# A change to a kernel

A Trainium2 kernel in raw Bass. Each change is traced through the code before it is run; then its result is given, and at the end why.

## The inputs

From the reference program:

~~~python
kernel_name = 'mk_gnn_resnorm_d4_gnn_r16_a76f2f'
~~~

The reference program's inputs, by name, type and shape:

~~~text
x: float32 [6250, 256]
src: int32 [100000]
dst: int32 [100000]
edge_attr_128: float32 [100000, 128]
edge_weight: float32 [100000]
L0_gnn_W: float32 [256, 256]
L0_gnn_b: float32 [256]
L1_gnn_W1: float32 [256, 256]
L1_gnn_b1: float32 [256]
L1_gnn_W2: float32 [256, 256]
L1_gnn_b2: float32 [256]
L1_gnn_eps: float32 []
L1_gnn_gamma: float32 [256]
L1_gnn_beta: float32 [256]
L2_gnn_eps: float32 [1]
L2_gnn_W1: float32 [256, 256]
L2_gnn_b1: float32 [256]
L2_gnn_g1: float32 [256]
L2_gnn_be1: float32 [256]
L2_gnn_W2: float32 [256, 256]
L2_gnn_b2: float32 [256]
L2_gnn_g2: float32 [256]
L2_gnn_be2: float32 [256]
L3_gnn_w_W: float32 [256, 256]
L3_gnn_w_b: float32 [256]
L3_gnn_ew_W: float32 [128, 256]
L3_gnn_ew_b: float32 [256]
L3_gnn_a_W: float32 [768, 1]
L3_gnn_a_b: float32 [1]
~~~

## The kernel

This version passes the check below. Parts that the changes do not touch are left out, as marked.

~~~python
from contextlib import ExitStack
import concourse.bass as bass
from concourse import mybir
P = 128
ALU = mybir.AluOpType
ACT = mybir.ActivationFunctionType
F32 = mybir.dt.float32
I32 = mybir.dt.int32
BF16 = mybir.dt.bfloat16
U8 = mybir.dt.uint8
AX_X = mybir.AxisListType.X
N_NODES = 6250
N_EDGES = 100000
D = 256
D_EDGE = 128
KC = D // P
T = -(-N_NODES // P)
LAST = N_NODES - (T - 1) * P
NPAD = T * P
COLS = 800
EP = N_EDGES // COLS
SLOPE = 0.2
LN_EPS = 1e-5
BN_EPS = 1e-5
G = 8
RG = 4
R = G * RG
# ... lines 28 to 34 left out
SC = 8
SG = 4
SITERS = COLS // (SC * SG)
EC = 4
# ... lines 39 to 48 left out
HW = D + 1
SB = 4
NB = -(-T // SB)
assert EP * COLS == N_EDGES and SB * (NB - 1) + 1 == T and NB % 2 and SITERS * SC * SG == COLS
def wait(eng, sem, n):
    if not isinstance(n, int) or n > 0:
        eng.wait_ge(sem, n)
# ... lines 56 to 60 left out
def batches(eng, body):
    body(0, 0, SB)
    body(1, 1, SB)
    with eng.Fori(1, (NB - 1) // 2) as i:
        for q in range(2):
            body(i * 2 + q, q, SB)
    body(NB - 1, 0, 1)
def staggered(eng, ahead, behind):
    def body(b, q, nt):
        ahead(b, q, nt)
        if not isinstance(b, int) or b > 0:
            behind(b - 1, 1 - q, SB)
    batches(eng, body)
    behind(NB - 1, 0, 1)
# ... lines 75 to 77 left out
def gnn_program(nc, a, out):
    with ExitStack() as ctx:
        def sb(name, shape, dt=F32):
            return ctx.enter_context(nc.sbuf_tensor(name, shape, dt))
        table = [nc.dram_tensor(f"table{i}", [NPAD, HW if i == 3 else D], F32).ap() for i in range(4)]
        rec_src = nc.dram_tensor("rec_src", [RECORDS, 4], F32).ap()
# ... lines 84 to 86 left out
        X = sb("X", [P, T, D])
        ACC = sb("ACC", [P, T * D])
        ZT = sb("ZT", [P, T * HW])
# ... lines 90 to 95 left out
        W = sb("W", [P, 2 * KC, D])
        bc = sb("bc", [P, 3, D])
        ewW = sb("ewW", [P, D])
        xT = sb("xT", [P, 2, KC, SB * P])
        z1 = sb("z1", [P, SB * D])
        ident = sb("ident", [P, P])
# ... lines 102 to 107 stand in the diff
        s1 = sb("s1", [P, T])
        s2 = sb("s2", [P, T])
        lin = sb("lin", [P, KC + 1])
        zsum = sb("zsum", [P, 2, 2, EC])
        endT = sb("endT", [P, 3, 3])
        next_key = sb("next_key", [P, 1], I32)
# ... lines 114 to 120 stand in the diff
        runmax = sb("runmax", [P, 2, 1 + G])
        corr = sb("corr", [P, 2, G])
        rsum = sb("rsum", [P, 2, G])
        ev = sb("ev", [P, G])
        bias = sb("bias", [P, 2, G])
        mv = sb("mv", [P, KC, 8])
        acc3 = ACC[:, :].rearrange("p (t w) -> p t w", w=D)
        accd = acc3[:, :, 0:D]
        ztf = ZT[:, 0:KC * NPAD].rearrange("p (k n) -> p k n", k=KC)
        ht = ZT[:, :].rearrange("p (t w) -> p t w", w=HW)
        o = T * HW - R * HW
        ring = ZT[:, o:].rearrange("p (s w) -> p s w", w=HW)
        ring_all = ZT[:, o:]
        o = 0
        logit = ZT[:, o:o + G * P].rearrange("p (s e) -> p s e", e=P)
# ... lines 136 to 157 left out
        slot_of = ZT[:, o:o + SLOTS]
        o += SLOTS
        unit_row = [ZT[:, o + i * UC * P:o + (i + 1) * UC * P].bitcast(I32).rearrange("p (c e) -> p c e", e=P)
                    for i in range(2)]
        unit_val = [ZT[:, o + i * UC * P:o + (i + 1) * UC * P].rearrange("p (c e) -> p c e", e=P)
                    for i in range(2)]
        o += 2 * UC * P
        unit_at = ZT[:, o:o + UC].bitcast(I32)
        unit_tile = ZT[:, o + UC:o + 2 * UC]
        assert o + 2 * UC <= 6 * COLS
        wsum = meta_dst[:, :, :].rearrange("p s f -> p (s f)")[:, 0:SLOTS + 1]
        flat_src = meta_src[:, :, :].rearrange("p s f -> p (s f)")
        relu_out = flat_src[:, 0:2 * EC * D].rearrange("p (q j d) -> p q j d", q=2, j=EC)
        line_out = flat_src[:, 2 * EC * D:2 * EC * (D + P)].rearrange("p (q j d) -> p q j d", q=2, j=EC)
        a_relu = bc[:, 1, :]
# ... lines 173 to 182 stand in the diff
            o = 160 + (2 * SB * 12 if n == 2 else 0)
            return cslot[:, o:o + 2 * SB * 12].rearrange("p (q j s) -> p q j s", q=2, j=SB)
        EWB, A3, B1, L2B1, G1, BE1, L2B2, G2, BE2 = range(0, 18, 2)
        EPS1, EPS2, AB = 18, 19, 20
# ... lines 187 to 189 left out
        def slot_sum(j):
            return ps[:, j // 2, (j % 2) * D:(j % 2 + 1) * D]
        def slot_done(n, j):
            return n + (2 if j % 2 == 0 and j + 1 < G else 1)
# ... lines 194 to 200 stand in the diff
          endT_psum endT_ready past_ready tile_psum tile_ready wT_psum wT_ready xT_psum
          xT_sbuf z_psum z_sbuf y_psum y_used attrT_psum attrT_sbuf ez_psum pay_ready
          scat_ready idx_ready idx_token sel_ready summed added acc_zero eps_ready
          ln_step0 ln_step1 ln_step2 ln_step3 stats_may act_may ln_step4 ln_step5
          ln_step_a ln_step_b ln_step_c rows_done acc_init scale_ready acc_scaled bn_in
# ... lines 206 to 208 left out
        sem = {n: ctx.enter_context(nc.semaphore(n)) for n in names.split()}
        gathered = [ctx.enter_context(nc.semaphore(f"gathered{i}")) for i in range(RG)]
        scattered = [ctx.enter_context(nc.semaphore(f"scattered{i}")) for i in range(SG)]
        ln_var = [ctx.enter_context(nc.semaphore(f"ln_var{i}")) for i in range(5)]
        ln_ready = [ctx.enter_context(nc.semaphore(f"ln_ready{i}")) for i in range(5)]
        ln_sqrt = [ctx.enter_context(nc.semaphore(f"ln_sqrt{i}")) for i in range(5)]
        scattered2 = [ctx.enter_context(nc.semaphore(f"scattered2_{i}")) for i in range(SG)]
        attr_in = [ctx.enter_context(nc.semaphore(f"attr_in{i}")) for i in range(AR)]
        TABLE_IN = [16 * NB * (i + 1) for i in range(4)]
        WEIGHTS = [80, 160, 192, 256]
        ZB = {1: 0, 2: NB, "2b": 2 * NB}
        YB = {0: 0, 1: NB, 3: 2 * NB}
        ESTEPS = COLS // EC
# ... lines 222 to 224 left out
        def tiles(view, b, nt):
            return view[:, b * SB:b * SB + nt] if isinstance(b, int) else view[:, bass.ds(b * SB, nt)]
# ... lines 227 to 235 left out
        def _(sp):
# ... lines 237 to 239 left out
            for into, dram in ((key[0], a["src"]), (key[1], a["dst"]), (run[0], a["edge_weight"])):
                rows = dram.rearrange("(p c) -> p c", c=COLS)
                sp.dma_start(into[0:120, :], rows[0:120, :]).then_inc(sem["keys_in"], 16)
                sp.dma_start(into[120:EP, :], rows[120:EP, :]).then_inc(sem["keys_in"], 16)
            sp.dma_start(X[:, 0:T - 1, :], a["x"][0:(T - 1) * P, :].rearrange("(t p) d -> p t d", p=P)).then_inc(sem["x_in"], 16)
            sp.dma_start(X[0:LAST, T - 1, :], a["x"][(T - 1) * P:, :]).then_inc(sem["x_in"], 16)
            sp.dma_start(W[:, 0:KC, :], a["L0_gnn_W"].rearrange("(m p) d -> p m d", p=P)).then_inc(sem["weights_in"], 16)
            sp.dma_start(bc[:, 0, :], a["L0_gnn_b"].rearrange("(a d) -> a d", a=1).to_broadcast([P, D])).then_inc(sem["weights_in"], 16)
            sp.dma_start(ewW[:, :], a["L3_gnn_ew_W"]).then_inc(sem["weights_in"], 16)
            aw = a["L3_gnn_a_W"].rearrange("n o -> (n o)")
            sp.dma_start(bc[:, 1, :], aw[2 * D:3 * D].rearrange("(a d) -> a d", a=1).to_broadcast([P, D])).then_inc(sem["weights_in"], 16)
            sp.dma_start(bc[:, 2, :], a["L3_gnn_ew_b"].rearrange("(a d) -> a d", a=1).to_broadcast([P, D])).then_inc(sem["weights_in"], 16)
            with nc.allow_non_contiguous_dma(reason="a few hundred words, once"):
# ... lines 253 to 256 left out
                for c, v in ((EPS1, a["L1_gnn_eps"]), (EPS2, a["L2_gnn_eps"]), (AB, a["L3_gnn_a_b"])):
                    sp.dma_start(col[:, c:c + 1], v.rearrange("(a d) -> a d", a=1).to_broadcast([P, 1])).then_inc(sem["cols_in"], 16)
# ... lines 259 to 261 left out
            for rows, into in ((row_src, key[0]), (row_dst, key[1])):
                sp.dma_start(rows.rearrange("r e -> (r e)").rearrange("(p c) -> p c", c=COLS), into).then_inc(sem["fill_in"], 16)
            def store0(b, q, nt):
                wait(sp, sem["y_used"], b + 1)
                rows = table[0][nodes(b, nt * P), :]
                sp.dma_start(rows.rearrange("(t p) d -> p t d", p=P),
                             z1[:, 0:nt * D].rearrange("p (t d) -> p t d", d=D)).then_inc(sem["table_in"], 16)
            batches(sp, store0)
            rows = a["edge_attr_128"].rearrange("(p c) d -> p c d", c=COLS)
            def load_attr(i):
                for u in range(ES):
                    n = i * ES + u
                    wait(sp, sem["pay_ready"], n - (AR - 1))
                    c = bass.ds(n * EC, EC)
                    sp.dma_start(attr[0:120, u % AR, :, :], rows[0:120, c, :]).then_inc(attr_in[u % AR], 16)
                    sp.dma_start(attr[120:EP, u % AR, :, :], rows[120:EP, c, :]).then_inc(attr_in[u % AR], 16)
            rounds(sp, SITERS, load_attr)
            for k in range(SG):
                sp.wait_ge(scattered[k], 16 * COLS // SG)
            rows = rec_src.rearrange("(l s) f -> l s f", l=P)
            sp.dma_start(meta_src[:, 0:HEAD, :], rows[:, 0:HEAD, :]).then_inc(sem["head_in"], 16)
            sp.dma_start(meta_src[:, HEAD:, :], rows[:, HEAD:, :]).then_inc(sem["records_in"], 16)
            with sp.If(read_order(sp) > 0):
                sp.wait_ge(sem["dst_sorted"], 1)
                for k in range(SG):
                    sp.wait_ge(scattered2[k], 16 * SC * SITERS)
                sp.dma_start(meta_dst[:, :, :], rec_dst.rearrange("(l s) f -> l s f", l=P)).then_inc(sem["records_dst"], 16)
                sp.wait_ge(sem["records_dst"], 16)
            def load_weights(w1, w2, vectors):
                for j, w in ((0, w1), (KC, w2)):
                    if w is not None:
                        sp.dma_start(W[:, j:j + KC, :], w.rearrange("(m p) d -> p m d", p=P)).then_inc(sem["weights_in"], 16)
                for j, v in enumerate(vectors):
                    sp.dma_start(bc[:, j, :], v.rearrange("(a d) -> a d", a=1).to_broadcast([P, D])).then_inc(sem["weights_in"], 16)
            def store_x(layer):
                def body(b, q, nt):
                    wait(sp, sem["rows_done"], b + ((layer - 1) * NB + 1))
# ... lines 299 to 306 stand in the diff
            load_weights(a["L3_gnn_w_W"], None, (a["L3_gnn_w_b"], aw[0:D], aw[D:2 * D]))
            def store_h(b, q, nt):
                wait(sp, sem["ht_ready"], b + 1)
                sp.dma_start(table[3][nodes(b, nt * P), :].rearrange("(t p) d -> p t d", p=P),
                             tiles(ht, b, nt)).then_inc(sem["table_in"], 16)
            batches(sp, store_h)
            def store_out(b, q, nt):
                wait(sp, sem["rows_done"], b + (3 * NB + 1))
                if nt == SB:
                    sp.dma_start(out[nodes(b, nt * P), :].rearrange("(t p) d -> p t d", p=P),
                                 tiles(X, b, nt)).then_inc(sem["stored"], 16)
                else:
                    sp.dma_start(out[b * SB * P:, :], X[0:LAST, b * SB, :]).then_inc(sem["stored"], 16)
            batches(sp, store_out)
            sp.wait_ge(sem["stored"], 16 * NB)
        @block.gpsimd
        def _(pool):
            pool.memset(ones[:, :], 1.0).then_inc(sem["consts"], 1)
# ... lines 325 to 335 left out
            pool.affine_select(out=before[:, :], in_=ones[:, :], compare_op=ALU.is_gt, fill=0.0, base=0,
                               pattern=[[1, P]], channel_multiplier=-1).then_inc(sem["ident_ready"], 1)
            record_bound = pool.to_reg(RECORDS - 1)
            node_bound = pool.to_reg(N_NODES - 1)
            row_bound = pool.to_reg(COLS - 1)
            def hold(held, before_this, ready, n):
# ... lines 342 to 347 stand in the diff
                        g = i * SG + k
                        hold("token2", g + 1, sem["scat2_ready"], g * 2 + 2)
                        for c in range(SC):
                            pool.indirect_dma_start(
                                rec_dst, bass.IndirectOffsetOnAxis(ap=sidx[:, k, c:c + 1], axis=0),
                                spay[:, k, c, 0:2], None,
                                bounds_check=record_bound, oob_is_err=False).then_inc(scattered2[k], 16)
            def scatter_src(c0, c1):
                for c in range(c0, c1):
                    if c % EC == 0:
                        pool.wait_ge(sem["pay_ready"], c // EC + 1)
                    pool.indirect_dma_start(
                        rec_src, bass.IndirectOffsetOnAxis(ap=rec_of[0][:, c:c + 1], axis=0),
                        pay_src[:, c, :], None,
                        bounds_check=record_bound, oob_is_err=False).then_inc(scattered[c % SG], 16)
# ... lines 363 to 370 left out
            def gather(layer):
                width = HW if layer == 3 else D
                ids = meta[layer]
                pool.wait_ge(sem["table_in"], TABLE_IN[layer])
                if layer == 0:
                    pool.wait_ge(sem["acc_zero"], 1)
                    pool.wait_ge(sem["head_in"], 16)
                if layer == 1:
                    pool.wait_ge(sem["dst_sorted"], 1)
                for s in range(SLOTS):
                    if layer == 0 and s == HEAD:
                        pool.wait_ge(sem["records_in"], 16)
                    wait(pool, sem["summed"], layer * SLOTS + s - R + 1)
                    pool.indirect_dma_start(
# ... lines 385 to 390 stand in the diff
            fetch_units()
            scatter_src(UNITS_AT, COLS)
            with pool.If(read_order(pool) > 0):
                pool.wait_ge(sem["idx_token"], 1)
# ... lines 395 to 402 stand in the diff
                def body(b, q, nt):
                    wait(act, sem["xT_psum"], b + (phase * NB + 1))
                    wait(act, sem[used], b + (used0 - 1))
                    for k in range(KC):
                        nc.scalar.copy(xT[:, q, k, 0:nt * P], ps[:, 2 * q + k, 0:nt * P]).then_inc(sem["xT_sbuf"], 1)
                return body
            act.wait_ge(sem["wT_psum"], 1)
            act.wait_ge(sem["weights_in"], WEIGHTS[0])
            nc.scalar.copy(W[:, KC:2 * KC, :], ps[:, 6, :].rearrange("p (k d) -> p k d", k=KC)).then_inc(sem["wT_ready"], 1)
            def rows0(b, q, nt):
                copy_xT(0, "y_psum", YB[0])(b, q, nt)
                wait(act, sem["y_psum"], b + 1)
                wait(act, sem["table_in"], b * 16)
                nc.scalar.copy(z1[:, 0:nt * D], psf[:, 512 * 4:512 * 4 + nt * D]).then_inc(sem["y_used"], 1)
            batches(act, rows0)
# ... lines 418 to 421 left out
            nc.scalar.activation(lin[:, 0:KC], col[:, A3:A3 + KC], ACT.Copy, scale=SLOPE).then_inc(sem["lin_ready"], 1)
            nc.scalar.activation(a_relu, a_relu, ACT.Copy, scale=1.0 - SLOPE).then_inc(sem["w_ready"], 1)
            act.wait_ge(sem["ew_psum"], 2)
            nc.scalar.copy(w_line, ps[:, 6, D:D + P]).then_inc(sem["w_ready"], 1)
            nc.scalar.copy(lin[:, KC:KC + 1], ps[:, 6, D + P:D + P + 1]).then_inc(sem["w_ready"], 1)
# ... lines 427 to 430 left out
            def hand_scatter(i):
                for k in range(SG):
                    wait(act, scattered2[k], i * (16 * SC))
                    c = bass.ds(i * (SG * SC) + k * SC, SC)
                    nc.scalar.copy(sidx[:, k, :], rec_of[1][:, c]).then_inc(sem["scat2_ready"], 1)
                    nc.scalar.copy(spay[:, k, :, 0:2], pay[1][:, c, :]).then_inc(sem["scat2_ready"], 1)
# ... lines 437 to 445 left out
            with act.If(read_order(act) > 0):
                act.wait_ge(sem["record_ready"], 2)
                rounds(act, SITERS, hand_scatter)
                act.wait_ge(sem["records_dst"], 16)
            def root(n):
                def body(b, q, nt):
                    wait(act, ln_var[n], b + 1)
                    nc.scalar.activation(norms(n)[:, q, 0:nt, 9], norms(n)[:, q, 0:nt, 8], ACT.Sqrt).then_inc(ln_sqrt[n], 1)
                return body
            def normalize(n):
                def body(b, q, nt):
                    wait(act, ln_ready[n], b + 1)
                    act.sem_inc(sem["act_may"], 1)
                    for j in range(nt):
                        t = b * SB + j
                        one = slice(t, t + 1) if isinstance(t, int) else bass.ds(t, 1)
                        ins = nc.scalar.activation(X[:, one, :].rearrange("p o d -> p (o d)"),
                                                   acc3[:, one, :].rearrange("p o d -> p (o d)"), ACT.Identity,
                                                   scale=norms(n)[:, q, j, 10:11], bias=norms(n)[:, q, j, 11:12])
                    ins.then_inc(sem["rows_done"], 1)
                return body
            def init_acc(layer):
                def body(b, q, nt):
                    wait(act, sem["rows_done"], b + ((layer - 1) * NB + 1))
                    act.sem_inc(sem["act_may"], 1)
                    eps = col[:, EPS1 + layer - 1:EPS1 + layer]
                    nc.scalar.activation(tiles(accd, b, nt), tiles(X[:, :, :], b, nt), ACT.Copy,
# ... lines 473 to 504 stand in the diff
                for j in range(G):
                    nc.scalar.activation(sel[:, q, j, :], other[:, j, :], ACT.Copy,
                                         scale=meta_src[:, bass.ds(c0 + j, 1), 2:3].rearrange("p o f -> p (o f)")).then_inc(sem["weighed"], 1)
                act.wait_ge(sem["weighed"], g * G + G)
# ... lines 509 to 514 left out
            def lin2(which):
                def body(b, q, nt):
                    if which == 0 and (not isinstance(b, int) or b + 1 < NB):
                        copy_xT(2, "z_psum", ZB[2])(b + 1, 1 - q, SB)
                    wait(act, sem["z_psum"], b + (ZB[2] + which * NB + 1))
                    act.sem_inc(sem["act_may"], 1)
                    bcol = (L2B1, L2B2)[which]
                    for m in range(KC):
                        nc.scalar.activation(ztf[:, m, nodes(b, nt * P)], ps[:, 4 + m, 0:nt * P], ACT.Identity,
                                             bias=col[:, bcol + m:bcol + m + 1]).then_inc(sem["z_sbuf"], 1)
# ... lines 525 to 529 left out
            def bn_relu(b, q, nt):
                for m in range(KC):
                    part = ztf[:, m, nodes(b, nt * P)]
                    nc.scalar.activation(part, part, ACT.Relu, bias=mv[:, m, 6:7],
                                         scale=mv[:, m, 5:6]).then_inc(sem["bn_applied"], 1)
# ... lines 535 to 550 left out
            def mask_logits(g):
# ... lines 552 to 554 left out
                for j in range(G):
                    nc.scalar.activation(logit[:, j, :], other[:, j, :], ACT.Identity, scale=-BIG,
                                         bias=ev[:, j:j + 1]).then_inc(sem["mask_part"], 1)
                act.wait_ge(sem["mask_part"], g * G + G)
                act.sem_inc(sem["mask_logit"], 1)
            def exponentials(g, q):
# ... lines 561 to 565 left out
                for j in range(G):
                    nc.scalar.activation(probT[:, j, :], att_bank(q)[:, j * P:(j + 1) * P], ACT.Exp,
                                         bias=bias[:, q, j:j + 1], accum_out=rsum[:, q, j:j + 1]).then_inc(sem["probT_ready"], 1)
            def copy_probs(g, q):
                wait(act, sem["p_psum"], g + 1)
                wait(act, sem["summed"], g * G + (3 * SLOTS - G))
# ... lines 572 to 582 left out
            nc.scalar.activation(ACC[:, :], ones[:, 0:1].to_broadcast([P, T * D]), ACT.Copy,
                                 scale=0.0).then_inc(sem["acc_init"], 1)
# ... lines 585 to 594 left out
            def scale(b, q, nt):
                for j in range(nt):
                    t = b * SB + j
                    one = slice(t, t + 1) if isinstance(t, int) else bass.ds(t, 1)
                    rows = acc3[:, one, :].rearrange("p o d -> p (o d)")
                    ins = nc.scalar.activation(rows, rows, ACT.Copy, scale=small[:, 1, one])
                ins.then_inc(sem["acc_scaled"], 1)
# ... lines 602 to 612 left out
        def _(pe):
# ... lines 614 to 626 left out
            def slot_tiles(n):
                pe.wait_ge(sem["past_ready"], n + 1)
                h = SLOTS // 2
                nc.tensor.matmul(ps[:, 7, 0:h], ones[0:T, :], past[0:T, 0:h], start=True, stop=True).then_inc(sem["tile_psum"], 1)
                pe.wait_ge(sem["tile_ready"], 2 * n + 1)
                nc.tensor.matmul(ps[:, 7, 0:h], ones[0:T, :], past[0:T, h:], start=True, stop=True).then_inc(sem["tile_psum"], 1)
            def turn(phase, view):
                def body(b, q, nt):
                    wait(pe, sem["xT_sbuf"], b * 2 + (2 * phase * NB - 2))
                    src = tiles(view, b, nt)
                    for k in range(KC):
# ... lines 638 to 640 left out
                    mm.then_inc(sem["xT_psum"], 1)
                return body
            def rows_out(b, nt, lhs, w0, b0, used0, bias_row=None):
                wait(pe, sem["y_used"], b + used0)
# ... lines 645 to 651 stand in the diff
                mm.then_inc(sem["y_psum"], 1)
            def columns_out(b, nt, rhs, w0, batch0):
                wait(pe, sem["z_sbuf"], b * 2 + 2 * batch0)
                for m in range(KC):
                    for k in range(KC):
                        mm = nc.tensor.matmul(ps[:, 4 + m, 0:nt * P], W[:, w0 + k, m * P:(m + 1) * P], rhs(k),
                                              start=(k == 0), stop=(k == KC - 1))
                mm.then_inc(sem["z_psum"], 1)
            pe.wait_ge(sem["weights_in"], WEIGHTS[0])
            pe.wait_ge(sem["ident_ready"], 2)
            for k in range(KC):
                for m in range(KC):
# ... lines 664 to 684 left out
            for m in range(KC):
                mm = nc.tensor.matmul(ps[:, 6, D + P:D + P + 1], col[:, EWB + m:EWB + m + 1].to_broadcast([P, P]),
                                      lin[:, m:m + 1], start=(m == 0), stop=(m == KC - 1))
            mm.then_inc(sem["ew_psum"], 1)
            pe.wait_ge(sem["y_used"], NB)
            pe.wait_ge(sem["split_ready"], 2)
# ... lines 691 to 696 left out
                mm.then_inc(sem["attrT_psum"], 1)
            def edge_z(i, u):
                q, n = u % 2, i * ES + u
                wait(pe, sem["attrT_sbuf"], n + 1)
# ... lines 701 to 707 stand in the diff
                for u in range(ES):
                    if not (last and u == ES - 1):
                        turn_attr(i, u + 1)
# ... lines 711 to 755 left out
                    nc.tensor.matmul(slot_sum(j), sel[:, k % 2, j, :], ring[:, k * G + j, 0:D],
                                     start=True, stop=True).then_inc(sem["summed"], 1)
            rounds(pe, ITERS, lambda i: aggregate(0, i))
# ... lines 759 to 764 stand in the diff
                columns_out(b, nt, lambda k: xT[:, q, k, 0:nt * P], 0, ZB[1])
# ... lines 766 to 772 stand in the diff
            pe.wait_ge(sem["weights_in"], WEIGHTS[2])
            turn(2, accd)(0, 0, SB)
            def lin2a(b, q, nt):
                if b + 1 < NB:
                    turn(2, accd)(b + 1, 1 - q, min(SB, T - (b + 1) * SB))
                wait(pe, sem["xT_sbuf"], b * 2 + (4 * NB + 2))
                columns_out(b, nt, lambda k: xT[:, q, k, 0:nt * P], 0, ZB[2])
            each_batch(lin2a)
            def lin2b(b, q, nt):
                pe.wait_ge(sem["bn_applied"], (b + 1) * KC)
                columns_out(b, nt, lambda k: ztf[:, k, nodes(b, nt * P)], KC, ZB["2b"])
            each_batch(lin2b)
            def turn_back(b, q, nt):
                pe.wait_ge(sem["bn_applied"], (NB + b + 1) * KC)
# ... lines 787 to 795 left out
            pe.wait_ge(sem["weights_in"], WEIGHTS[3])
            def node_rows(b, q, nt):
                wait(pe, sem["rows_done"], b + (2 * NB + 1))
# ... lines 799 to 839 left out
        def _(dve):
            chain = {"dve_chain": 0, "branch_chain": 0}
            linked = ["dve_chain"]
            def link(ins):
                n = linked[0]
                chain[n] += 1
                ins.then_inc(sem[n], 1)
                dve.wait_ge(sem[n], chain[n])
# ... lines 848 to 891 left out
            def rank_edges(n, which):
# ... lines 893 to 899 left out
                for b in range(T):
                    wait(dve, sem["ranked"], which * T + b - 1)
                    v.tensor_tensor_scan(run[b % 2], ones[:, 0:1].to_broadcast([P, COLS]), mask[:, b, :],
                                         small[:, 5, b:b + 1], ALU.mult, ALU.add).then_inc(sem["scanned"], 1)
# ... lines 904 to 911 left out
                v.scalar_tensor_tensor(rec_of[which], lane, float(SLOTS), slot, ALU.mult, ALU.add).then_inc(sem["record_ready"], 1)
                dve.wait_ge(sem["record_ready"], which + 1)
            def tiles_of_slots(n, into):
# ... lines 915 to 920 left out
                for j in range(2):
                    dve.wait_ge(sem["tile_psum"], 2 * n + j + 1)
                    v.tensor_scalar(into[:, j * h:(j + 1) * h], ps[:, 7, 0:h], float(T - 1), float(D), ALU.min,
                                    ALU.mult).then_inc(sem["tile_ready"], 1)
            def rows_from(bank, b, nt, into, add, signal):
                src = psf[:, 512 * bank:512 * bank + nt * D].rearrange("p (t d) -> p t d", d=D)
                v.tensor_tensor(into, src, add, ALU.add).then_inc(sem[signal], 1)
# ... lines 928 to 930 left out
            v.tensor_scalar(col[:, EPS1:EPS2 + 1], col[:, EPS1:EPS2 + 1], 1.0, None, ALU.add).then_inc(sem["eps_ready"], 1)
            dve.wait_ge(sem["weights_in"], WEIGHTS[0])
            dve.wait_ge(sem["fill_in"], FILL_IN)
            dve.wait_ge(sem["table_in"], TABLE_IN[0])
            link(v.memset(z_bias, 0.0))
            for i in range(3):
                link(v.tensor_copy(term, left[i % 2]))
# ... lines 938 to 944 stand in the diff
            dve.wait_ge(sem["w_ready"], 3)
            def edge_sums(i, u):
                q, n = u % 2, i * ES + u
                wait(dve, sem["edge_part"], n * 8)
                wait(dve, sem["ez_psum"], n + 1)
                for j in range(EC):
                    z = ps[:, 2 + 2 * q + j // 2, (j % 2) * D:(j % 2 + 1) * D]
                    v.scalar_tensor_tensor(relu_out[:, q, j, :], z, 0.0, a_relu, ALU.max, ALU.mult,
                                           accum_out=zsum[:, q, 0, j:j + 1]).then_inc(sem["edge_part"], 1)
                for j in range(EC):
                    v.scalar_tensor_tensor(line_out[:, q, j, :], attr[:, u % AR, j, :], 1.0, w_line, ALU.mult, ALU.mult,
                                           accum_out=zsum[:, q, 1, j:j + 1]).then_inc(sem["edge_part"], 1)
                wait(dve, sem["edge_part"], n * 8 + 8)
                v.scalar_tensor_tensor(pay_src[:, bass.ds(n * EC, EC), 3], zsum[:, q, 0, :], lin[:, KC:KC + 1],
                                       zsum[:, q, 1, :], ALU.add, ALU.add).then_inc(sem["pay_ready"], 1)
# ... lines 960 to 976 left out
            v.tensor_tensor(ends[:, 1, 2, :], ends[:, 1, 2, :], ends[:, 1, 1, :], ALU.subtract).then_inc(sem["ends_ready"], 1)
# ... lines 978 to 980 left out
            v.tensor_tensor(slot_of[0:T, :], slot_of[0:T, :], past[0:T, :], ALU.subtract).then_inc(sem["unit_values"], 1)
# ... lines 982 to 991 left out
            dve.wait_ge(sem["pay_ready"], ESTEPS)
# ... lines 993 to 1013 left out
                dve.wait_ge(sem["records_dst"], 16)
# ... lines 1015 to 1023 left out
                    wait(dve, sem["summed"], g * G + (layer * SLOTS - G))
# ... lines 1025 to 1042 left out
                        wait(dve, sem["summed"], slot_done(n, j))
# ... lines 1044 to 1062 left out
            def norm_steps(name, per_batch):
                done = [0]
                def step(b, ins):
                    done[0] += 1
                    ins.then_inc(sem[name], 1)
                    wait(dve, sem[name], b * per_batch + ((done[0] - 1) % per_batch + 1))
                return step
            def pass_on():
                dve.sem_inc(sem["stats_may"], 1)
            def row_stats(n, step, rows, b, q, nt):
                s = norms(n)[:, q]
                pass_on()
                for j in range(nt):
                    ins = v.bn_stats(s[:, j, 0:6], tile_of(rows, b, j))
                step(b, ins)
                pass_on()
                for j in range(nt):
                    ins = v.bn_aggr(s[:, j, 6:8], s[:, j, 0:6])
                step(b, ins)
                v.tensor_scalar(s[:, 0:nt, 8], s[:, 0:nt, 7], LN_EPS, None, ALU.add).then_inc(ln_var[n], 1)
            def one_over(n, step, b, q, nt):
                wait(dve, ln_sqrt[n], b + 1)
                if n in LN_PLACE:
                    wait(dve, sem["rows_done"], b + (LN_PLACE[n] * NB - 1))
                s = norms(n)[:, q, 0:nt]
                step(b, v.reciprocal(s[:, :, 10], s[:, :, 9]))
                if n in LN_PLACE:
                    v.scalar_tensor_tensor(s[:, :, 11], s[:, :, 6], -1.0, s[:, :, 10], ALU.mult, ALU.mult).then_inc(ln_ready[n], 1)
            def tile_of(view, b, j):
                t = b * SB + j
                one = slice(t, t + 1) if isinstance(t, int) else bass.ds(t, 1)
                return view[:, one, :].rearrange("p o d -> p (o d)")
            dve.wait_ge(sem["head_in"], 16)
            dve.wait_ge(sem["records_in"], 16)
            aggregate_all(0)
            def stats0(b, q, nt):
                row_stats(0, stats_step0, accd, b, q, nt)
            def rows_0(b, q, nt):
                one_over(0, recip_step0, b, q, nt)
            stats_step0, recip_step0 = norm_steps("ln_step0", 2), norm_steps("ln_step1", 1)
            staggered(dve, stats0, rows_0)
# ... lines 1104 to 1136 stand in the diff
                def gather_stats(b, q, nt):
                    wait(dve, sem["z_sbuf"], b * 2 + 2 * (ZB[2] + which * NB + 1))
                    n = nt * P if not isinstance(b, int) else min(nt * P, N_NODES - b * SB * P)
                    for m in range(KC):
                        v.bn_stats(stats[:, m, bass.ds(b, 1), :].rearrange("p o s -> p (o s)"),
                                   ztf[:, m, nodes(b, n)]).then_inc(sem["bn_in"], 1)
                batches(dve, gather_stats)
                dve.wait_ge(sem["bn_in"], (which + 1) * NB * KC)
                for m in range(KC):
                    link(v.bn_aggr(mv[:, m, 0:2], stats[:, m, :, :].rearrange("p b s -> p (b s)")))
                v.tensor_scalar(mv[:, :, 2], mv[:, :, 1], BN_EPS, None, ALU.add).then_inc(sem["bn_var"], 1)
                dve.wait_ge(sem["bn_sqrt"], which + 1)
                link(v.reciprocal(mv[:, :, 4], mv[:, :, 3]))
                link(v.tensor_tensor(mv[:, :, 5], mv[:, :, 4], col[:, g:g + 2], ALU.mult))
                link(v.tensor_tensor(mv[:, :, 7], mv[:, :, 0], mv[:, :, 5], ALU.mult))
                v.tensor_tensor(mv[:, :, 6], col[:, be:be + 2], mv[:, :, 7], ALU.subtract).then_inc(sem["bn_scale"], 1)
# ... lines 1153 to 1162 left out
            dve.wait_ge(sem["weights_in"], WEIGHTS[3])
            h_step = norm_steps("h_step", 2)
            def node_rows(b, q, nt):
                wait(dve, sem["y_psum"], b + (YB[3] + 1))
                h = tiles(ht, b, nt)[:, :, 0:D]
                rows_from(4, b, nt, h, over_batch(bc[:, 0, :], nt), "y_used")
                wait(dve, sem["y_used"], b + (YB[3] + 1))
                h_step(b, v.scalar_tensor_tensor(h, h, SLOPE, h, ALU.mult, ALU.max))
                for j in range(nt):
                    t = b * SB + j
                    one = slice(t, t + 1) if isinstance(t, int) else bass.ds(t, 1)
                    row = tile_of(ht[:, :, 0:D], b, j)
                    v.scalar_tensor_tensor(tile_of(accd, b, j), row, 1.0, bc[:, 1, :], ALU.mult, ALU.mult,
                                           accum_out=s1[:, one])
                    ins = v.scalar_tensor_tensor(other_out[:, 0, j, :], row, 1.0, bc[:, 2, :], ALU.mult, ALU.mult,
                                                 accum_out=s2[:, one])
                h_step(b, ins)
                v.tensor_copy(tiles(ht, b, nt)[:, :, D], s2[:, nodes_of(b, nt)]).then_inc(sem["ht_ready"], 1)
            batches(dve, node_rows)
            dve.wait_ge(sem["h_step"], 2 * NB)
            v.tensor_scalar(s1[:, :], s1[:, :], col[:, AB:AB + 1], None, ALU.add).then_inc(sem["s1_ready"], 1)
# ... lines 1184 to 1248 left out
                        wait(dve, sem["summed"], slot_done(n, j))
# ... lines 1250 to 1286 left out
            def sums(b, q, nt):
                wait(dve, sem["acc_scaled"], b + 1)
                rows = tiles(accd, b, nt)
# ... lines 1290 to 1315 left out
~~~

## The check

Each version is built for the chip and then run in the instruction-level simulator with its race detector on. The run must end, and the outputs must be finite and agree with the reference within bounds. A version can fail by a data race, a semaphore race, a deadlock, NaN or inf, wrong values, a read of memory that it has not written, or a refusal by the build. The simulator fills memory that was never written with NaN and refuses most reads of bytes that still belong to an earlier tile.

## Change 1, to the kernel above

~~~diff
--- before.py
+++ after.py
@@ -102,6 +102,8 @@
         iota = sb("iota", [P, P])
         ones = sb("ones", [P, P])
         before = sb("before", [P, P])
+        bias16 = sb("bias16", [P, 2, D], BF16)
+        ones16 = sb("ones16", [P, P], BF16)
         col = sb("col", [P, 24])
         ends = sb("ends", [P, 3, 3, T])
         small = sb("small", [P, 6, T])
@@ -114,7 +116,7 @@
         unordered = sb("unordered", [P, 2])
         seen = sb("seen", [P, 1], I32)
         sidx = sb("sidx", [P, SG, SC], I32)
-        spay = sb("spay", [P, SG, SC, 4])
+        spay = sb("spay", [P, SG, SC, 2])
         token = sb("token", [P, 1])
         lane_no = sb("lane_no", [P, 1])
         att = sb("att", [P, 5, G])
@@ -173,10 +175,10 @@
         ewT = z1[:, 0:D]
         w_line = z1[:, D:D + P]
         z_bias = z1[:, 384:640].bitcast(BF16)
-        ones16 = z1[:, 640:704].bitcast(BF16)
         term = z1[:, 704:832].bitcast(BF16)
         left = [bc[:, 2, :], relu_out[:, 0, 0, :]]
         attrT = xT[:, :, :, :].rearrange("p q k n -> p (q k) n")
+        b2_left, b2_term = ZT[:, 0:D], ZT[:, D:D + P].bitcast(BF16)
         meta = [meta_src, meta_dst, meta_src, meta_src]
         slot_tile = [tile_src, tile_dst, tile_src, tile_src]
         def norms(n):
@@ -194,7 +196,7 @@
         def att_bank(q):
             return psf[:, (4 + 2 * q) * 512:(4 + 2 * q) * 512 + G * P]
         names = """units_known units_in unit_values unit_psum dst_sorted order_known branch_chain
-          records_dst scat2_ready token2 edge_part split_ready w_ready weighed one_ready
+          records_dst split_chain bias_split n1_done g1_done p1_part p1_done scat2_ready token2 edge_part split_ready w_ready weighed one_ready
           scaled mask_part run_done weight_ready prefix_out ew_psum lin_ready consts
           ident_ready zeroed keys_in x_in fill_in records_in head_in table_in stored weights_in
           cols_in dve_chain counted prefix scanned ranked record_ready ends_ready
@@ -299,8 +301,9 @@
                     sp.dma_start(table[layer][nodes(b, nt * P), :].rearrange("(t p) d -> p t d", p=P),
                                  tiles(X, b, nt)).then_inc(sem["table_in"], 16)
                 batches(sp, body)
+            sp.wait_ge(sem["pay_ready"], ESTEPS)
+            load_weights(a["L1_gnn_W1"], a["L1_gnn_W2"], (a["L1_gnn_b2"], a["L1_gnn_gamma"], a["L1_gnn_beta"]))
             store_x(1)
-            load_weights(a["L1_gnn_W1"], a["L1_gnn_W2"], (a["L1_gnn_b2"], a["L1_gnn_gamma"], a["L1_gnn_beta"]))
             store_x(2)
             load_weights(a["L2_gnn_W1"], a["L2_gnn_W2"], ())
             sp.wait_ge(sem["back_psum"], NB)
@@ -342,6 +345,9 @@
                 pool.wait_ge(sem[held], before_this)
                 pool.wait_ge(ready, n)
                 pool.tensor_tensor(token[0:1, :], token[0:1, :], token[0:1, :], ALU.add).then_inc(sem[held], 1)
+            def linked(ins, n):
+                ins.then_inc(sem["split_chain"], 1)
+                pool.wait_ge(sem["split_chain"], n)
             def scatter_dst():
                 with pool.Fori(0, SITERS) as i:
                     for k in range(SG):
@@ -385,6 +391,28 @@
                         ring[:, s % R, 0:width], None, table[layer],
                         bass.IndirectOffsetOnAxis(ap=ids[:, s, 0:1].bitcast(I32), axis=0),
                         bounds_check=node_bound, oob_is_err=False).then_inc(gathered[s // G % RG], 16)
+            def split_b2():
+                pool.wait_ge(sem["weights_in"], WEIGHTS[1])
+                n = 0
+                linked(pool.memset(bias16[:, 0, :], 0.0), n + 1)
+                linked(pool.tensor_copy(b2_term, bc[:, 0, :]), n + 2)
+                linked(pool.tensor_copy(bias16[0:1, 0, :], b2_term[0:1, :]), n + 3)
+                linked(pool.tensor_tensor(b2_left, bc[:, 0, :], b2_term, ALU.subtract), n + 4)
+                linked(pool.tensor_copy(b2_term, b2_left), n + 5)
+                linked(pool.tensor_copy(bias16[32:33, 0, :], b2_term[32:33, :]), n + 6)
+                linked(pool.tensor_tensor(b2_left, b2_left, b2_term, ALU.subtract), n + 7)
+                pool.tensor_copy(bias16[64:65, 0, :], b2_left[64:65, :]).then_inc(sem["bias_split"], 1)
+            def finish_rows():
+                for b in range(NB):
+                    nt = min(SB, T - b * SB)
+                    rows = tiles(accd, b, nt)
+                    beta = bc[:, 2, :].rearrange("p (o d) -> p o d", o=1).to_broadcast([P, nt, D])
+                    pool.wait_ge(sem["g1_done"], b + 1)
+                    pool.tensor_tensor(rows, rows, beta, ALU.add).then_inc(sem["p1_part"], 1)
+                    pool.wait_ge(sem["p1_part"], b * 2 + 1)
+                    pool.tensor_scalar(rows, rows, 0.0, None, ALU.max).then_inc(sem["p1_part"], 1)
+                    pool.wait_ge(sem["p1_part"], b * 2 + 2)
+                    pool.tensor_tensor(rows, rows, tiles(X, b, nt), ALU.add).then_inc(sem["p1_done"], 1)
             pool.wait_ge(sem["fill_in"], FILL_IN)
             pool.wait_ge(sem["record_ready"], 1)
             scatter_src(0, UNITS_AT)
@@ -395,8 +423,12 @@
                 pool.tensor_tensor(token[0:1, :], token[0:1, :], token[0:1, :], ALU.add).then_inc(sem["token2"], 1)
                 scatter_dst()
                 pool.wait_ge(sem["token2"], SITERS * SG + 1)
-            for layer in range(4):
-                gather(layer)
+            gather(0)
+            split_b2()
+            gather(1)
+            finish_rows()
+            gather(2)
+            gather(3)
         @block.scalar
         def _(act):
             def copy_xT(phase, used, used0):
@@ -473,32 +505,37 @@
                                          scale=eps).then_inc(sem["acc_init"], 1)
                 return body
             act.wait_ge(sem["eps_ready"], 1)
-            def rows_0(b, q, nt):
-                normalize(0)(b, q, nt)
-                init_acc(1)(b, q, nt)
-            staggered(act, root(0), rows_0)
+            staggered(act, root(0), normalize(0))
+            batches(act, init_acc(1))
             copy_xT(1, "z_psum", ZB[1])(0, 0, SB)
-            def mlp1(b, q, nt):
-                wait(act, sem["z_psum"], b + 1)
-                wait(act, sem["y_psum"], b + YB[1])
+            def hidden(b, nt):
+                act.wait_ge(sem["z_psum"], b + 1)
+                act.wait_ge(sem["y_psum"], b + YB[1])
                 for m in range(KC):
                     nc.scalar.activation(z1[:, m * 512:m * 512 + nt * P], ps[:, 4 + m, 0:nt * P], ACT.Relu,
                                          bias=col[:, B1 + m:B1 + m + 1]).then_inc(sem["z_sbuf"], 1)
-                if not isinstance(b, int) or b > 0:
-                    root(1)(b - 1, 1 - q, SB)
-                if not isinstance(b, int) or b + 1 < NB:
-                    copy_xT(1, "z_psum", ZB[1])(b + 1, 1 - q, SB)
-                if not isinstance(b, int) or b > 0:
-                    root(2)(b - 1, 1 - q, SB)
-                if not isinstance(b, int) or b > 1:
-                    normalize(2)(b - 2, q, SB)
-                    init_acc(2)(b - 2, q, SB)
-            batches(act, mlp1)
-            root(1)(NB - 1, 0, 1)
-            root(2)(NB - 1, 0, 1)
-            for b, nt in ((NB - 2, SB), (NB - 1, 1)):
-                normalize(2)(b, b % 2, nt)
-                init_acc(2)(b, b % 2, nt)
+            def normalize_inner(b, q, nt):
+                act.wait_ge(ln_ready[1], b + 1)
+                for j in range(nt):
+                    row = acc3[:, b * SB + j, :]
+                    nc.scalar.activation(row, row, ACT.Identity, scale=norms(1)[:, q, j, 10:11],
+                                         bias=norms(1)[:, q, j, 11:12]).then_inc(sem["n1_done"], 1)
+            def batch(b):
+                return b, b % 2, min(SB, T - b * SB)
+            for b in range(NB + 5):
+                if b < NB:
+                    hidden(b, min(SB, T - b * SB))
+                if 1 <= b <= NB:
+                    root(1)(*batch(b - 1))
+                if b + 1 < NB:
+                    copy_xT(1, "z_psum", ZB[1])(*batch(b + 1))
+                if 4 <= b < NB + 4:
+                    root(2)(*batch(b - 4))
+                if 1 <= b <= NB:
+                    normalize_inner(*batch(b - 1))
+                if 5 <= b:
+                    normalize(2)(*batch(b - 5))
+            batches(act, init_acc(2))
             def weigh(g, c0, q):
                 wait(act, sem["one_ready"], g + 1)
                 wait(act, sem["summed"], g * G + (2 * SLOTS - G))
@@ -645,7 +682,7 @@
                 for j in range(nt):
                     o = ps[:, b0 + j // 2, (j % 2) * D:(j % 2 + 1) * D]
                     if bias_row is not None:
-                        nc.tensor.matmul(o, ones[0:1, :], bias_row, start=True, stop=False)
+                        nc.tensor.matmul(o, ones[0:1, :] if b0 == 4 else ones16[:, :], bias_row, start=True, stop=False)
                     for k in range(KC):
                         mm = nc.tensor.matmul(o, lhs(k, j), W[:, w0 + k, :], start=(k == 0 and bias_row is None),
                                               stop=(k == KC - 1))
@@ -701,7 +738,7 @@
                 wait(pe, sem["pay_ready"], n - 1)
                 for j in range(EC):
                     o = ps[:, 2 + 2 * q + j // 2, (j % 2) * D:(j % 2 + 1) * D]
-                    nc.tensor.matmul(o, ones16, z_bias[:, 0:D], start=True, stop=False)
+                    nc.tensor.matmul(o, ones16[:, :], z_bias[:, 0:D], start=True, stop=False)
                     mm = nc.tensor.matmul(o, attrT[:, u % 4, j * P:(j + 1) * P], ewW[:, :], start=False, stop=True)
                 mm.then_inc(sem["ez_psum"], 1)
             def edge_round(i, last=False):
@@ -759,6 +796,7 @@
             rounds(pe, ITERS, lambda i: aggregate(1, i), first=False)
             pe.wait_ge(sem["added"], 2 * SLOTS)
             pe.wait_ge(sem["weights_in"], WEIGHTS[1])
+            pe.wait_ge(sem["bias_split"], 1)
             turn(1, accd)(0, 0, SB)
             def mlp1(b, q, nt):
                 wait(pe, sem["xT_sbuf"], b * 2 + (2 * NB + 2))
@@ -766,7 +804,7 @@
                 if b + 1 < NB:
                     turn(1, accd)(b + 1, 1 - q, min(SB, T - (b + 1) * SB))
                 wait(pe, sem["z_sbuf"], b * 2 + 2)
-                rows_out(b, nt, lambda k, j: z1[:, k * 512 + j * P:k * 512 + (j + 1) * P], KC, 6, YB[1])
+                rows_out(b, nt, lambda k, j: z1[:, k * 512 + j * P:k * 512 + (j + 1) * P], KC, 6, YB[1], bias16[:, 0, :])
             each_batch(mlp1)
             rounds(pe, ITERS, lambda i: aggregate(2, i), first=False)
             pe.wait_ge(sem["added"], 3 * SLOTS)
@@ -938,7 +976,7 @@
                 link(v.tensor_copy(z_bias[32 * i:32 * i + 1, 0:D], term[32 * i:32 * i + 1, :]))
                 if i < 2:
                     link(v.tensor_tensor(left[1 - i], left[i], term, ALU.subtract))
-            v.memset(ones16, 1.0).then_inc(sem["split_ready"], 1)
+            v.memset(ones16[:, :], 1.0).then_inc(sem["split_ready"], 1)
             dve.wait_ge(sem["dve_chain"], chain["dve_chain"])
             v.memset(zsum[:, :, :, :], 0.0).then_inc(sem["split_ready"], 1)
             dve.wait_ge(sem["split_ready"], 2)
@@ -1104,33 +1142,47 @@
             dve.wait_ge(sem["acc_init"], NB)
             aggregate_all(1)
             dve.wait_ge(sem["weights_in"], WEIGHTS[1])
-            stepA, stepB, stepC = norm_steps("ln_step_a", 3), norm_steps("ln_step_b", 6), norm_steps("ln_step_c", 1)
             def over_batch(vec, nt):
                 return vec.rearrange("p (o d) -> p o d", o=1).to_broadcast([P, nt, D])
-            def mlp1(b, q, nt):
-                wait(dve, sem["y_psum"], b + (YB[1] + 1))
+            def batch_stats(n, b, nt):
+                s = norms(n)[:, b % 2]
+                for j in range(nt):
+                    ins = v.bn_stats(s[:, j, 0:6], acc3[:, b * SB + j, :])
+                link(ins)
+                for j in range(nt):
+                    ins = v.bn_aggr(s[:, j, 6:8], s[:, j, 0:6])
+                link(ins)
+                v.tensor_scalar(s[:, 0:nt, 8], s[:, 0:nt, 7], LN_EPS, None, ALU.add).then_inc(ln_var[n], 1)
+            def scale_and_shift(n, b, nt):
+                dve.wait_ge(ln_sqrt[n], b + 1)
+                s = norms(n)[:, b % 2, 0:nt]
+                link(v.reciprocal(s[:, :, 10], s[:, :, 9]))
+                v.scalar_tensor_tensor(s[:, :, 11], s[:, :, 6], -1.0, s[:, :, 10], ALU.mult,
+                                       ALU.mult).then_inc(ln_ready[n], 1)
+            def add_inputs(b, nt):
+                dve.wait_ge(sem["y_psum"], b + (YB[1] + 1))
+                rows_from(6, b, nt, tiles(accd, b, nt), tiles(X[:, :, :], b, nt), "y_used")
+                dve.wait_ge(sem["y_used"], b + (YB[1] + 1))
+                batch_stats(1, b, nt)
+            def times_gamma(b, nt):
+                dve.wait_ge(sem["n1_done"], b * SB + nt)
                 rows = tiles(accd, b, nt)
-                rows_from(6, b, nt, rows, tiles(X[:, :, :], b, nt), "y_used")
-                wait(dve, sem["y_used"], b + (YB[1] + 1))
-                stepA(b, v.tensor_tensor(rows, rows, over_batch(bc[:, 0, :], nt), ALU.add))
-                row_stats(1, stepA, accd, b, q, nt)
-                if not isinstance(b, int) or b > 0:
-                    last1(b - 1, 1 - q, SB)
-                one_over(1, stepB, b, q, nt)
-                for j in range(nt):
-                    ins = v.scalar_tensor_tensor(tile_of(accd, b, j), tile_of(accd, b, j), norms(1)[:, q, j, 6:7],
-                                                 bc[:, 1, :], ALU.subtract, ALU.mult)
-                stepB(b, ins)
-                for j in range(nt):
-                    ins = v.scalar_tensor_tensor(tile_of(accd, b, j), tile_of(accd, b, j), norms(1)[:, q, j, 10:11],
-                                                 bc[:, 2, :], ALU.mult, ALU.add)
-                stepB(b, ins)
-                stepB(b, v.scalar_tensor_tensor(rows, rows, 0.0, tiles(X[:, :, :], b, nt), ALU.max, ALU.add))
-                row_stats(2, stepB, accd, b, q, nt)
-            def last1(b, q, nt):
-                one_over(2, stepC, b, q, nt)
-            batches(dve, mlp1)
-            last1(NB - 1, 0, 1)
+                v.tensor_tensor(rows, rows, over_batch(bc[:, 1, :], nt), ALU.mult).then_inc(sem["g1_done"], 1)
+            def nodes_in(b):
+                return min(SB, T - b * SB)
+            for b in range(NB + 4):
+                if 1 <= b <= NB:
+                    scale_and_shift(1, b - 1, nodes_in(b - 1))
+                if 2 <= b < NB + 2:
+                    times_gamma(b - 2, nodes_in(b - 2))
+                if 4 <= b:
+                    wait(dve, sem["rows_done"], NB + b - 5)
+                    scale_and_shift(2, b - 4, nodes_in(b - 4))
+                if b < NB:
+                    add_inputs(b, nodes_in(b))
+                if 3 <= b < NB + 3:
+                    dve.wait_ge(sem["p1_done"], b - 2)
+                    batch_stats(2, b - 3, nodes_in(b - 3))
             dve.wait_ge(sem["acc_init"], 2 * NB)
             aggregate_all(2)
             for which, (g, be) in enumerate(((G1, BE1), (G2, BE2))):
~~~

### Trace

1. The hunks in order:
   - New SBUF tensors `bias16 [P,2,D]` and `ones16 [P,P]`, both bf16.
   - `spay` narrows from 4 to 2 words.
   - The `z1` alias of `ones16` goes. `b2_left` and `b2_term` alias ZT columns 0..383.
   - Six semaphores are added.
   - The sync queue loads the L1 weights before `store_x(1)`, behind `pay_ready >= ESTEPS`.
   - Pool gains `linked`, `split_b2` and `finish_rows`, between the gathers.
   - ScalarE separates `init_acc` from normalizing and runs an unrolled L1 pipeline.
   - PE adds a bias matmul in banks 6 and 7 and a wait on `bias_split`.
   - VectorE gets an unrolled L1 pipeline. The old bias, gamma, beta and relu steps go.

2. Space and names. Growth is 1024 + 256 - 256 = 1024 bytes per partition. The metadata and `cslot` are declared in lines left out, so the total cannot be formed. The printed readers of `spay` use only `0:2`, and `scatter_dst` sends exactly two words. Six semaphores join a printed list of roughly a hundred, under the 256 on the core, of which some are reserved.

3. Does the early load overwrite live weights? The old contents are L0 W and its transpose, `bc[:,0]`, `a_relu` in `bc[:,1]` and `bc[:,2]`. `store0` waits `y_used` up to NB, and ACT raises it only after `y_psum`, so the L0 row matmuls are finished. `left[0]` is consumed before `split_ready`. Each `pay_ready` increment follows `wait(dve, sem["edge_part"], n * 8 + 8)`, so at ESTEPS = 200 every `a_relu` read is complete. The edge matmuls read `ewW`, not W. Counts are 80, then five loads to 160, two to 192, four to 256, matching `WEIGHTS`. The printed waits for 80 come before the edge work whose end gates the second set, so the new increments cannot serve them.

4. `split_b2` scratch in ZT 0..383: is an earlier tenant live? It runs after `gather(0)` has been issued, whose last slots wait `summed >= SLOTS-R`. Those sums need VectorE selections made after ranking and after `records_dst` in the branch. `gather(0)` also waited `records_in`, which follows the scatter completions. The ring starts at (49-32)*257 = 4369, so gathers in flight land elsewhere. Key, rank and scatter tenants are closed by those waits. The exact offsets in lines 136 to 157 are left out. Later `ztf` writes descend from PE, which waited `bias_split`.

5. Values of the split. Pool zeroes `bias16[:,0,:]`, then copies rows 0, 32 and 64 from `b2_term`, `b2_term` and `b2_left`. The arithmetic is t0, then t1 = bf16(b-t0), then b-t0-t1. `ZT[:, D:D+P]` bitcast has 256 bf16 elements, equal to D. Every producer is followed by its `split_chain` wait for 1 through 7, which meets the Trainium skill's GPSIMD reference on successive Pool instructions. All operands are SBUF. `bias16` plane 1 is neither written nor read.

6. PE bias group. `ones16[:, :]` times `bias16[:,0,:]` contracts 128 rows, of which three are nonzero, all written before `bias_split`. `ones16` is full from the memset before `split_ready`. The group is `start=True`, then K matmuls with `start=False`. Slots j=0,1 share bank 6 and j=2,3 share bank 7, but each group closes before the next opens. The Trainium skill's PSUM page says a first matmul clears bits, not data, so the finished half survives. `y_used >= NB+b` protects reuse of banks 6 and 7.

7. Pipeline deadlock, with NB=13.
   - Trip 0: ACT `hidden(0)` waits `z_psum` 1, fed by the earlier `copy_xT(0)`. VectorE `add_inputs(0)` waits `y_psum` 14.
   - Trip 6: VectorE `scale_and_shift(1,5)` needs `root(1)(5)`, early in ACT trip 6. `times_gamma(4)` waits `n1_done` 20, from ACT trip 5. `scale_and_shift(2,2)` waits `rows_done` 14, normalize(2) batch 0 in ACT trip 5, and `root(2)(2)` in ACT trip 6. That root needs `batch_stats(2,2)` from VectorE trip 5. ACT `normalize_inner(5)` needs the scale made at the start of VectorE trip 6.
   - `p1_done` 4 at trip 6 needs Pool batch 3, whose `g1_done` came at VectorE trip 5.
   - Last: VectorE trip 16 scales batch 12; ACT trip 17 normalizes it. `n1_done` is 48+1 = 49, matching T. No cycle appears.

8. Norm slots of depth two. For LN1 batch m, columns 10 and 11 are rewritten at trip m+1, while ACT reads batch m-2. `times_gamma(m-2)` at trip m waited `n1_done` for it. Column 8 of m-2 was read before `ln_sqrt[1]` reached m-1. Column 9 of m-2 was read by a linked reciprocal before `ln_var[1]` for m. For LN2, scaling m waits `rows_done >= NB+m-1`, meaning batches 0..m-2 finished. Column 8 again follows `ln_sqrt[2]`. Both reuses are ordered.

9. ACC and X across engines. VectorE writes the sum, waits `y_used` and links the stats. ACT normalizes after `ln_ready[1]`; VectorE multiplies after `n1_done`; Pool follows `g1_done`, with `p1_part` 2b+1 and 2b+2 between stages; VectorE stats follow `p1_done`. PE's transpose of ACC batch b precedes `y_psum` for b. Pool reads X[b] before `p1_done`, and ACT overwrites X[b] only after `ln_ready[2]`. The table-1 store finished earlier because `gather(1)` waited `table_in`. The mathematics is normalize, gamma, beta, relu, plus X, as before.

10. Split `init_acc`. Layer 1 waits `rows_done` b+1 and posts 13; layer 2 waits b+14 and reaches 26. VectorE waits NB and 2*NB. Printed code only increments `act_may` and `stats_may`; no printed wait uses them, so the removed `pass_on` calls strand nothing visible. Hidden(0) overwrites `z1` after `z_psum`, which PE raises after all edge matmuls that read `z_bias`.

11. The forecast is that it passes. The riskiest new access is Pool's ZT scratch while layer 0 is still being summed; the line that closes it as far as printed is `wait(pool, sem["summed"], layer * SLOTS + s - R + 1)`. Remaining doubt lies in the omitted ZT layout and the unformed space total.

Verdict before the run: it passes the check (chance of passing: 77 in 100).

### Result

The version failed with a data race.

~~~text
RaceCondition: Serialization hazard (Pool instruction with Q7 core 2 reading SBUF partitions 32-47 then Pool instruction with Q7 core 0 reading SBUF partitions 32-47): the earlier instruction completes at semaphore $208 >= 3328 and engine Pool has only waited for $208 >= 3200 when the current instruction issues; two Q7 cores both reading, or both writing, the same 16 SBUF partitions at the same time can corrupt data and hang the Pool engine (seen on trn2 hardware). Make the Pool engine wait for the earlier instruction's completion before it issues the current one.
Earlier instruction:
I-3238 :  PL DMACopy wait:S[summed]>=776 out=[dt.float32@ZT_set+6168:[[12593, 128], [1, 256]]] in=[dt.float32@table0_set:[[256, 6272], [1, 256]], dt.int32@meta_src_set+3228:[[3328, 128], [1, 1]], R[Pool_val_6249_536]] queue=qPoolDynamic mode=Copy oob_is_err=False cce_op=AluOpType.bypass single_packet=False ant_dge_precooked=False  update:S[gathered0]+=16
Current instruction:
I-3298 :  PL TensorCopy wait:S[split_chain]>=5 out=[dt.bfloat16@bias16_set+16384:[[512, 1], [1, 256]]] in=[dt.bfloat16@ZT_set+806464:[[25186, 1], [1, 256]]]  update:S[split_chain]++1
~~~

## Trying a fix

The earlier instruction is a layer-0 gather: `summed >= 776` gives s = 807, the last slot on `gathered[0]`. Its core 2 reads indices in partitions 32-47. The current copy, `b2_term[32:33, :]` in the added `split_b2`, starts at partition 32, so core 0 reads those partitions. Pool knows only `gathered[0] >= 3200`; its slot waits lag by R, and `split_chain` does not cover the gathers. The message shows 3328 words per `meta_src` lane, so SLOTS = 832 and each gather semaphore ends layer 0 at 16 * 832 / 4 = 3328. All four are waited for, because the copies from 32 and 64 meet every last round. The same slip follows: the copy from partition 64 posts `bias_split`, unwaited by Pool, before `gather(1)`. Waits inside `split_b2` keep the split on Pool.

~~~diff
--- before.py
+++ after.py
@@ -394,4 +394,6 @@
             def split_b2():
                 pool.wait_ge(sem["weights_in"], WEIGHTS[1])
+                for k in range(RG):
+                    pool.wait_ge(gathered[k], 16 * SLOTS // RG)
                 n = 0
                 linked(pool.memset(bias16[:, 0, :], 0.0), n + 1)
@@ -403,4 +405,5 @@
                 linked(pool.tensor_tensor(b2_left, b2_left, b2_term, ALU.subtract), n + 7)
                 pool.tensor_copy(bias16[64:65, 0, :], b2_left[64:65, :]).then_inc(sem["bias_split"], 1)
+                pool.wait_ge(sem["bias_split"], 1)
             def finish_rows():
                 for b in range(NB):
~~~

All layer-0 gathers complete before the shifted copies, and the last copy completes before `gather(1)`. The waits need only gathers already issued and Pool's own copy, so they add no cycle. Layer-1 gather increments are issued after the waits for 3328, so they cannot race with them. No space is added. The remaining risk is a second fault hidden behind this one, in the long unrolled layer-1 pipeline or the left-out ZT layout; the traced orders make passing the likelier outcome. Chance of passing: 79 in 100.

The patched version passed the check.

The pass confirms that both waits together satisfy the check and that the pipeline ends with right values; it was not run on a chip. The patch cures the fault and keeps the split on Pool. Placed before the `memset`, the gather waits also give up the overlap of the first five split operations, which start at partition 0, with the last gathers. No run tested the `bias_split` wait alone, so its need rests on the code.

## Why change 1 failed

The deciding rule comes from the message: two Q7 cores may not both read, or both write, the same 16 partitions at once. A compute operand's start partition decides which core serves it, while a gather's index reads follow the partition itself.

Before the change, the printed Pool work after a layer's gathers was the next layer's gathers, with the same mapping of cores to partitions, so unfinished gathers did no harm. On trn2 hardware the hazard can corrupt data and hang the Pool engine.

The trace in hindsight. Step 5 fell short. "Every producer is followed by its `split_chain` wait" and "All operands are SBUF" hold, but the step did not ask which Q7 core serves an operand that starts at partition 32 or 64. It also did not ask what Pool has waited for when `gather(1)` follows the last copy, which posts `bias_split`. The skill's warning that it cited is about reading what another core wrote, but this pair is two reads.

Step 4 treated gathers in flight only as writes to the ring and ignored that each also reads `ids[:, s, 0:1]`. Step 11 then took the `summed` wait as the closing line, though it leaves the last R = 32 gathers unproved when `split_b2()` begins. The exposure is readable in the printed code once the message's rule is known.

The counts in steps 3 and 7 recount correctly, and the patched version's pass supports the pipeline as simulated. The trace named no second fault.

To carry over. When compute is added on the Pool queue near indirect DMAs, ask for each operand which Q7 core serves which partitions; a start partition other than 0 can change that. Where a different core reads, or writes, the same 16 partitions as an earlier indirect DMA does, Pool must know that DMA complete, for example by a wait, directly or through a semaphore that another engine raises after it. Check the other side too: such a compute instruction has to complete before Pool issues a gather in which another core reads, or writes, those partitions.
